# Per-parity completion semaphores for the x tile loads in the pre-LN graph-attention kernel (SP load path and VectorE statistics path)

A Trainium2 kernel in raw Bass, reviewed for correctness before it was run.

## The reference

~~~python
import numpy as np
import jax
import jax.numpy as jnp
def _softmax(x, axis=-1):
    return jax.nn.softmax(x, axis=axis)
def _gelu(x):
    return jax.nn.gelu(x, approximate=True)
def _silu(x):
    return jax.nn.silu(x)
def _sigmoid(x):
    return jax.nn.sigmoid(x)
def _layernorm(x, axis=-1, eps=1e-5):
    m = jnp.mean(x, axis=axis, keepdims=True)
    v = jnp.var(x, axis=axis, keepdims=True)
    return (x - m) / jnp.sqrt(v + eps)
def _scatter_add(tgt, idx, src, axis=0):
    return tgt.at[idx].add(src)
def _segment_sum(src, seg, n):
    return jax.ops.segment_sum(src, seg, n)
kernel_name = 'mk_adj_preln_d1_adj_1024_567e30'
def setup_inputs(seed: int = 0):
    np.random.seed(seed)
    _w = jnp.asarray
    def _rec_inputs():
        import jax
        import jax.numpy as jnp
        _gk = jax.random.key(seed)
        x = -0.0003929 + 0.9999 * jax.random.normal(jax.random.fold_in(_gk, 1), (32, 512, 1024), jnp.float32)
        _a = jax.random.bernoulli(jax.random.fold_in(_gk, 2), 0.0625, (512, 512))
        _a = jnp.logical_or(_a, jnp.swapaxes(_a, -1, -2))
        _a = jnp.logical_or(_a, jnp.eye(512, dtype=bool))
        _af = _a.astype(jnp.float32)
        _af = _af * jax.random.uniform(jax.random.fold_in(_gk, 3), (512, 512), jnp.float32, 0.05, 0.198159)
        adj = _af
        return x, adj
    x, adj = _rec_inputs()
    def _L0_gnn_setup():
        import jax, jax.numpy as jnp
        import numpy as np
        NEG_SLOPE = 0.01
        key = jax.random.key(seed)
        k1, k2, k3, k4, k5 = jax.random.split(key, 5)
        B, C, N, O = (32, 512, 1024, 512)
        x = jax.random.normal(k1, (B, C, N), dtype=jnp.float32)
        wq = jax.random.normal(k2, (C,), dtype=jnp.float32) * (1.0 / np.sqrt(C))
        wk = jax.random.normal(k3, (C,), dtype=jnp.float32) * (1.0 / np.sqrt(C))
        wm = jax.random.normal(k4, (O, C), dtype=jnp.float32) * (1.0 / np.sqrt(C))
        bm = jax.random.normal(k5, (O,), dtype=jnp.float32) * 0.01
        return {'x': x, 'wq': wq, 'wk': wk, 'wm': wm, 'bm': bm}
    _L0_gnn_all = _L0_gnn_setup()
    _L0_gnn_in = {k: v for k, v in _L0_gnn_all.items() if k in ('wq', 'wk', 'bm', )}
    del _L0_gnn_all
    return {
        "x": x,
        "adj": adj,
        "L0_gnn_wq": _L0_gnn_in["wq"],
        "L0_gnn_wk": _L0_gnn_in["wk"],
        "L0_gnn_bm": _L0_gnn_in["bm"],
    }
def reference(x, adj, L0_gnn_wq, L0_gnn_wk, L0_gnn_bm):
    import jax
    import jax.numpy as jnp
    def _L0_gnn_ref(x, wq, wk, wm, bm):
        import jax, jax.numpy as jnp
        import numpy as np
        NEG_SLOPE = 0.01
        q = jnp.einsum('c,bcn->bn', wq, x)
        k = jnp.einsum('c,bcn->bn', wk, x)
        scores = q[:, None, :] + k[:, :, None]
        scores = jnp.where(scores > 0, scores, NEG_SLOPE * scores)
        att = jax.nn.softmax(scores, axis=-1)
        agg = jnp.einsum('bcn,bmn->bcm', x, att)
        out = jnp.einsum('oc,bcm->bom', wm, agg) + bm[None, :, None]
        return jax.nn.relu(out)
    h = jnp.maximum(_layernorm(x, axis=-1), 0.0)
    x = x + _L0_gnn_ref(h, L0_gnn_wq, L0_gnn_wk, adj, L0_gnn_bm)
    return x
_drawn_inputs = setup_inputs
def setup_inputs(seed=0):
    import zlib
    import numpy as np
    out = dict(_drawn_inputs(seed))
    spreads = {}
    factors = {'L0_gnn_wq': 8.0, 'L0_gnn_wk': 8.0, 'L0_gnn_bm': 8.0}
    for name, (base, spread) in spreads.items():
        noise = np.random.default_rng([zlib.crc32(name.encode()), seed]).standard_normal(out[name].shape)
        drawn = base * np.exp(spread * noise) if base else spread * noise
        out[name] = jnp.asarray(drawn.astype(out[name].dtype))
    for name, factor in factors.items():
        out[name] = (out[name] * factor).astype(out[name].dtype)
    return out
~~~

## The kernel before

This version failed with a semaphore race:

~~~text
SemaphoreRace: DVE (I-1401) waits for semaphore $100 x_loaded0 >= 16, which can be met by SP (I-55) (incremented it to 16) and also by SP (I-59) (incremented it to 32): on hardware the wait may pass after either.
~~~

~~~python
import concourse.bass as bass
from concourse import mybir
from contextlib import ExitStack
def preln_graph_attention_kernel(
    nc: bass.Bass,
    x: bass.AP,
    adj: bass.AP,
    wq: bass.AP,
    wk: bass.AP,
    bm: bass.AP,
    out: bass.AP,
):
    f32, f16, bf16, u32 = mybir.dt.float32, mybir.dt.float16, mybir.dt.bfloat16, mybir.dt.uint32
    ALU = mybir.AluOpType
    ACT = mybir.ActivationFunctionType
    AX = mybir.AxisListType
    NB, C, N = x.shape
    O = adj.shape[0]
    P = 128
    CT, OT, NT = C // P, O // P, N // P
    MH = 512
    HALVES = N // MH
    GROUPS = HALVES * OT
    XS = 3
    OB = 4
    WC = O + 2
    WB = WC // 2
    EPS = 1e-5
    SLOPE = 0.01
    ATT_SCALE = 2.0 ** 15
    Z_CAP = 80.0
    MIN_SCALE = 2.0 ** -120
    EXPONENT_BITS = 0x7F800000
    q_dram = nc.dram_tensor("q_row", [N], f32).ap()
    ab_dram = nc.dram_tensor("ab_rows", [2, N], f32).ap()
    ctx = ExitStack()
    with ctx:
        def sb(name, shape, dt):
            return ctx.enter_context(nc.sbuf_tensor(name, shape, dt))
        def sem(name):
            return ctx.enter_context(nc.semaphore(name))
        x_sb = sb("x_sb", [P, XS, CT, N], f32)
        h_sb = sb("h_sb", [P, 2, CT, N], f16)
        y_sb = sb("y_sb", [P, 2, 2, NT, WC], f16)
        att_sb = sb("att_sb", [P, 2, HALVES, 2, NT, MH], f16)
        w_sb = sb("w_sb", [P, 2, CT, WC], f16)
        rows = sb("rows", [P, 2, N], f32)
        xn = sb("xn", [P, 2, N], f32)
        att_a = sb("att_a", [P, 2, MH], f32)
        att_f = sb("att_f", [P, 2, MH], f32)
        relu_out = sb("relu_out", [P, 2, MH], f32)
        unused = sb("unused", [P, N], bf16)
        stats = sb("stats", [P, CT, 2, 6], f32)
        mean_var = sb("mean_var", [P, CT, 2], f32)
        var_eps = sb("var_eps", [P, CT], f32)
        minus_half = sb("minus_half", [P, CT], f32)
        three_halves = sb("three_halves", [P, CT], f32)
        eps = sb("eps", [P, CT], f32)
        rs0 = sb("rs0", [P, CT], f32)
        rs1 = sb("rs1", [P, CT], f32)
        rs2 = sb("rs2", [P, CT], f32)
        rs3 = sb("rs3", [P, CT], f32)
        rstd = sb("rstd", [P, CT], f32)
        qk_col = sb("qk_col", [P, 2, NT], f32)
        qmax = sb("qmax", [P, 3], f32)
        z_col = sb("z_col", [P, 2, NT], f32)
        r_col = sb("r_col", [P, NT], f32)
        e_col = sb("e_col", [P, 2, NT], f32)
        den = sb("den", [P, NT], f32)
        rden = sb("rden", [P, NT], f32)
        ab_col = sb("ab_col", [P, 2, NT], f32)
        bias = sb("bias", [P, OT], f32)
        out_scale = sb("out_scale", [P, OT], f32)
        qk_scale = sb("qk_scale", [P, 2], f32)
        prep = att_sb[:, :, :, :, :, :].rearrange("p a b c d e -> p (a b c d e)").bitcast(f32)
        adj_f = prep[:, 0:OT * C].rearrange("p (o c) -> p o c", o=OT)
        adj_s = prep[:, OT * C:2 * OT * C].rearrange("p (o c) -> p o c", o=OT)
        qk_all = prep[:, 2 * OT * C:2 * OT * C + 2 * C].rearrange("p (j c) -> p j c", j=2)
        at = 2 * OT * C + 2 * C
        ident = prep[:, at:at + P]
        qk_w = prep[:, at + P:at + P + 2 * CT].rearrange("p (j c) -> p j c", j=2)
        qk_ws = prep[:, at + P + 8:at + P + 8 + 2 * CT].rearrange("p (j c) -> p j c", j=2)
        amax = prep[:, at + P + 16:at + P + 22]
        amax_g = prep[:, at + P + 24:at + P + 30]
        pow2 = prep[:, at + P + 32:at + P + 38]
        inv2 = prep[:, at + P + 40:at + P + 46]
        psY = ctx.enter_context(nc.psum_tensor("psY", [P, 2, 2, 512], f32))
        psO = ctx.enter_context(nc.psum_tensor("psO", [P, OB, MH], f32))
        x_loaded = [sem(f"x_loaded{o}") for o in range(CT)]
        x_stored = [sem(f"x_stored{o}") for o in range(OT)]
        s_w = sem("weights_loaded")
        s_prep = sem("prep_step")
        s_ident = sem("ident_ready")
        s_const = sem("const_ready")
        s_wT = sem("adj_transposed")
        s_whi = sem("w_hi_ready")
        s_w_ready = sem("w_ready")
        s_stats = sem("stats_ready")
        s_mv = sem("mean_var_ready")
        s_rs = sem("rstd_step")
        s_rstd = sem("rstd_ready")
        s_xn = sem("xn_ready")
        s_hhi = sem("h_hi_ready")
        s_h = sem("h_ready")
        s_ydone = sem("y_done")
        s_yhi = sem("y_hi_ready")
        s_y = sem("y_ready")
        s_qk = sem("qk_ready")
        s_qout = sem("q_in_dram")
        s_qbc = sem("q_spread")
        s_qmax = sem("qmax_step")
        s_z = sem("z_step")
        s_e = sem("e_ready")
        s_den = sem("den_ready")
        s_rden = sem("rden_ready")
        s_ab = sem("ab_ready")
        s_about = sem("ab_in_dram")
        s_abbc = sem("ab_spread")
        s_a = sem("att_a_ready")
        s_af = sem("att_f_ready")
        s_ahi = sem("att_hi_ready")
        s_att = sem("att_ready")
        s_odone = sem("out_done")
        s_relu = sem("out_bank_free")
        s_added = sem("relu_out_free")
        block = ctx.enter_context(nc.Block())
        def slots(eng, slot):
            slot(-1, 1)
            with eng.Fori(0, (NB - 2) // 2) as i:
                for par in range(2):
                    slot(eng.snap(2 * i + par), par)
            slot(NB - 2, 0)
            slot(NB - 1, 1)
        def last(s):
            return NB - 1 - s if isinstance(s, int) else 2
        def x_tile(eng, b, o, lo=0, hi=N):
            if isinstance(b, int):
                return x_sb[:, b % XS, o, lo:hi]
            return x_sb[:, bass.ds(b, 1), o, lo:hi]
        def x_slot(eng, b):
            return b if isinstance(b, int) else eng.snap(b % XS)
        @block.sync
        def _(sp):
            sp.dma_start(adj_f, adj.rearrange("(t p) c -> p t c", p=P)).then_inc(s_w, 16)
            for j, w in enumerate((wq, wk)):
                sp.dma_start(qk_all[:, j, :], w.rearrange("(a c) -> a c", a=1).broadcast_to([P, C])).then_inc(s_w, 16)
            def load_x(b, need_store):
                for o in range(CT):
                    if need_store is not None:
                        sp.wait_ge(x_stored[o], need_store)
                    src = x[b, o * P:(o + 1) * P, :] if isinstance(b, int) else \
                        x[bass.ds(b, 1), o * P:(o + 1) * P, :].rearrange("b p n -> p b n")
                    sp.dma_start(x_tile(sp, x_slot(sp, b), o), src).then_inc(x_loaded[o], 16)
            load_x(0, None)
            load_x(1, None)
            def slot(s, par):
                if last(s) >= 2 and not (isinstance(s, int) and s < 0):
                    load_x(s + 2, s * 16)
                if last(s) >= 1:
                    sp.wait_ge(s_qk, s + 2)
                    sp.dma_start(q_dram.rearrange("(p t) -> p t", t=NT), qk_col[:, 0, :]).then_inc(s_qout, 16)
                    sp.wait_ge(s_qout, (s + 2) * 16)
                    sp.wait_ge(s_att, (s + 1) * 2 * NT)
                    sp.dma_start(rows[:, 0, :], q_dram.rearrange("(a n) -> a n", a=1).broadcast_to([P, N]))\
                      .then_inc(s_qbc, 16)
                    sp.wait_ge(s_ab, s + 2)
                    sp.dma_start(ab_dram.rearrange("j (p t) -> p j t", t=NT), ab_col[:, :, :]).then_inc(s_about, 16)
                    sp.wait_ge(s_about, (s + 2) * 16)
                    sp.dma_start(rows[:, :, :],
                                 ab_dram.rearrange("(a j) n -> a j n", a=1).broadcast_to([P, 2, N]))\
                      .then_inc(s_abbc, 16)
                if not (isinstance(s, int) and s < 0):
                    xs = x_slot(sp, s)
                    for o in range(OT):
                        sp.wait_ge(s_added, s * GROUPS + (2 + GROUPS - OT + o + 1))
                        dst = out[s, o * P:(o + 1) * P, :] if isinstance(s, int) else \
                            out[bass.ds(s, 1), o * P:(o + 1) * P, :].rearrange("b p n -> p b n")
                        sp.dma_start(dst, x_tile(sp, xs, o)).then_inc(x_stored[o], 16)
            slots(sp, slot)
            for o in range(OT):
                sp.wait_ge(x_stored[o], 16 * NB)
        @block.gpsimd
        def _(pool):
            nc.gpsimd.memset(ident, 0.0).then_inc(s_ident, 1)
            nc.gpsimd.memset(minus_half[:, :], -0.5)
            nc.gpsimd.memset(three_halves[:, :], 1.5)
            nc.gpsimd.memset(eps[:, :], EPS).then_inc(s_const, 1)
            nc.gpsimd.memset(relu_out[:, 0, :], 0.0).then_inc(s_added, 1)
            nc.gpsimd.memset(relu_out[:, 1, :], 0.0).then_inc(s_added, 1)
            pool.wait_ge(s_ident, 1)
            nc.gpsimd.affine_select(out=ident, in_=ident, compare_op=ALU.not_equal, fill=1.0, base=0,
                                    pattern=[[-1, P]], channel_multiplier=1).then_inc(s_ident, 1)
            pool.wait_ge(s_const, 1)
            def inverse_root(b):
                pool.wait_ge(s_mv, b + 1)
                nc.gpsimd.tensor_tensor(var_eps[:, :], mean_var[:, :, 1], eps[:, :], ALU.add).then_inc(s_rs, 1)
                pool.wait_ge(s_rs, b * 6 + 1)
                nc.gpsimd.tensor_tensor(rs0[:, :], var_eps[:, :], minus_half[:, :], ALU.pow).then_inc(s_rs, 1)
                pool.wait_ge(s_rs, b * 6 + 2)
                nc.gpsimd.tensor_tensor(rs1[:, :], var_eps[:, :], rs0[:, :], ALU.mult).then_inc(s_rs, 1)
                pool.wait_ge(s_rs, b * 6 + 3)
                nc.gpsimd.tensor_tensor(rs2[:, :], rs1[:, :], rs0[:, :], ALU.mult).then_inc(s_rs, 1)
                pool.wait_ge(s_rs, b * 6 + 4)
                nc.gpsimd.tensor_tensor(rs3[:, :], rs2[:, :], minus_half[:, :], ALU.mult).then_inc(s_rs, 1)
                pool.wait_ge(s_rs, b * 6 + 5)
                nc.gpsimd.tensor_tensor(rs1[:, :], rs3[:, :], three_halves[:, :], ALU.add).then_inc(s_rs, 1)
                pool.wait_ge(s_rs, b * 6 + 6)
                nc.gpsimd.tensor_tensor(rstd[:, :], rs1[:, :], rs0[:, :], ALU.mult).then_inc(s_rstd, 1)
            inverse_root(0)
            def slot(s, par):
                if last(s) >= 2:
                    inverse_root(s + 2)
                if isinstance(s, int) and s < 0:
                    return
                xs = x_slot(pool, s)
                for g in range(GROUPS):
                    half, o = divmod(g, OT)
                    pool.wait_ge(s_relu, s * GROUPS + (CT + g + 1))
                    xt = x_tile(pool, xs, o, half * MH, (half + 1) * MH)
                    nc.gpsimd.tensor_tensor(xt, xt, relu_out[:, g % 2, :], ALU.add).then_inc(s_added, 1)
            slots(pool, slot)
        @block.scalar
        def _(act):
            act.dma_start(bias[:, :], bm.rearrange("(t p) -> p t", p=P), allow_slow_non_contiguous=True).then_inc(s_w, 16)
            for j, w in enumerate((wq, wk)):
                act.dma_start(qk_w[:, j, :], w.rearrange("(t p) -> p t", p=P), allow_slow_non_contiguous=True)\
                   .then_inc(s_w, 16)
            for c in range(CT):
                act.wait_ge(s_wT, c + 1)
                nc.scalar.activation(w_sb[:, 0, c, 0:O], psO[:, c, :], ACT.Copy).then_inc(s_whi, 1)
            def h_hi(b, o):
                act.wait_ge(s_xn, b * CT + (o + 1))
                nc.scalar.activation(h_sb[:, 0, o, :], xn[:, o % 2, :], ACT.Relu).then_inc(s_hhi, 1)
            def exps(b):
                act.wait_ge(s_z, b * 2 + 2)
                nc.scalar.activation(r_col[:, :], z_col[:, 1, :], ACT.Exp)
                nc.scalar.activation(e_col[:, 0, :], qk_col[:, 0, :], ACT.Exp, bias=qmax[:, 1:2])
                nc.scalar.activation(e_col[:, 1, :], qk_col[:, 0, :], ACT.Exp, bias=qmax[:, 2:3], scale=SLOPE)
                nc.scalar.activation(rows[:, 1, :], rows[:, 0, :], ACT.Exp, bias=qmax[:, 2:3], scale=SLOPE)
                nc.scalar.activation(rows[:, 0, :], rows[:, 0, :], ACT.Exp, bias=qmax[:, 1:2]).then_inc(s_e, 1)
            def a_part(b, half, t):
                i = half * NT + t
                if isinstance(b, int) and b == 0 and i < 2:
                    pass
                else:
                    act.wait_ge(s_af, b * 2 * NT + (i - 1))
                if t == 0:
                    act.wait_ge(s_abbc, b * 16 + 16)
                nc.scalar.activation(att_a[:, i % 2, :], rows[:, 0, half * MH:(half + 1) * MH], ACT.Copy,
                                     scale=e_col[:, 0, t:t + 1]).then_inc(s_a, 1)
            def att_hi(b, par, half, t):
                i = half * NT + t
                act.wait_ge(s_af, b * 2 * NT + (i + 1))
                nc.scalar.activation(att_sb[:, par, half, 0, t, :], att_f[:, i % 2, :], ACT.Copy)\
                  .then_inc(s_ahi, 1)
            def y_hi(b, par, t):
                act.wait_ge(s_ydone, b * NT + (t + 1))
                nc.scalar.activation(y_sb[:, par, 0, t, :].rearrange("p (j c) -> p j c", j=2),
                                     psY[:, t % 2, :, 0:WB], ACT.Copy).then_inc(s_yhi, 1)
            def relu(s, g):
                act.wait_ge(s_odone, s * GROUPS + (g + 1))
                act.wait_ge(s_added, s * GROUPS + (g + 1))
                nc.scalar.activation(relu_out[:, g % 2, :], psO[:, g % OB, :], ACT.Relu,
                                     bias=bias[:, g % OT:g % OT + 1],
                                     scale=out_scale[:, g % OT:g % OT + 1]).then_inc(s_relu, 1)
            for o in range(CT):
                h_hi(0, o)
            def slot(s, par):
                first = isinstance(s, int) and s < 0
                for t in range(NT):
                    if not first:
                        a_part(s, 1, t)
                        if t >= 1:
                            att_hi(s, par, 1, t - 1)
                    if last(s) >= 1:
                        y_hi(s + 1, 1 - par, t)
                if not first:
                    att_hi(s, par, 1, NT - 1)
                if last(s) >= 1:
                    exps(s + 1)
                if not first:
                    for g in range(3):
                        relu(s, g)
                if last(s) >= 2:
                    for o in range(CT):
                        h_hi(s + 2, o)
                if not first:
                    for g in range(3, 5):
                        relu(s, g)
                if last(s) >= 1:
                    for t in range(NT):
                        a_part(s + 1, 0, t)
                        if t >= 1:
                            att_hi(s + 1, 1 - par, 0, t - 1)
                        if t == 4 and not first:
                            relu(s, 5)
                    att_hi(s + 1, 1 - par, 0, NT - 1)
                elif not first:
                    relu(s, 5)
                if not first:
                    relu(s, 6)
                    relu(s, 7)
            slots(act, slot)
        @block.vector
        def _(dve):
            dve.wait_ge(s_w, 16 * 6)
            for o in range(OT):
                nc.vector.reduce_max(amax[:, o:o + 1], adj_f[:, o, :], AX.X, apply_absolute_value=True)
            for j in range(2):
                step = nc.vector.reduce_max(amax[:, OT + j:OT + j + 1], qk_all[:, j, :], AX.X,
                                            apply_absolute_value=True)
            step.then_inc(s_prep, 1)
            dve.wait_ge(s_prep, 1)
            nc.vector.tensor_scalar(amax_g, amax, MIN_SCALE, None, ALU.max).then_inc(s_prep, 1)
            dve.wait_ge(s_prep, 2)
            nc.vector.tensor_scalar(pow2.bitcast(u32), amax_g.bitcast(u32), EXPONENT_BITS, None,
                                    ALU.bitwise_and).then_inc(s_prep, 1)
            dve.wait_ge(s_prep, 3)
            nc.vector.reciprocal(inv2, pow2).then_inc(s_prep, 1)
            nc.vector.tensor_scalar(out_scale[:, :], pow2[:, 0:OT], 1.0 / ATT_SCALE, None, ALU.mult)
            nc.vector.tensor_copy(qk_scale[:, :], pow2[:, OT:OT + 2])
            dve.wait_ge(s_prep, 4)
            for o in range(OT):
                nc.vector.tensor_scalar(adj_s[:, o, :], adj_f[:, o, :], inv2[:, o:o + 1], None, ALU.mult)
            for j in range(2):
                step = nc.vector.tensor_scalar(qk_ws[:, j, :], qk_w[:, j, :], inv2[:, OT + j:OT + j + 1], None,
                                               ALU.mult)
            step.then_inc(s_prep, 1)
            dve.wait_ge(s_prep, 5)
            nc.vector.tensor_copy(w_sb[:, 0, :, O:WC].rearrange("p c j -> p j c"), qk_ws).then_inc(s_prep, 1)
            dve.wait_ge(s_prep, 6)
            nc.vector.tensor_tensor(w_sb[:, 1, :, O:WC].rearrange("p c j -> p j c"), qk_ws,
                                    w_sb[:, 0, :, O:WC].rearrange("p c j -> p j c"), ALU.subtract)
            for c in range(CT):
                dve.wait_ge(s_whi, c + 1)
                nc.vector.tensor_tensor(w_sb[:, 1, c, 0:O], psO[:, c, :], w_sb[:, 0, c, 0:O], ALU.subtract)\
                  .then_inc(s_relu, 1)
            def layer_stats(b):
                xs = x_slot(dve, b)
                for o in range(CT):
                    dve.wait_ge(x_loaded[o], b * 16 + 16)
                    for j in range(2):
                        step = nc.vector.bn_stats(stats[:, o, j, :],
                                                  x_tile(dve, xs, o, j * 512, (j + 1) * 512))
                step.then_inc(s_stats, 1)
                dve.wait_ge(s_stats, b + 1)
                dve.nop(nofuse=True)
                for o in range(CT):
                    step = nc.vector.bn_aggr(mean_var[:, o, :], stats[:, o, :, :].rearrange("p a b -> p (a b)"))
                step.then_inc(s_mv, 1)
            def layer_norm(b):
                xs = x_slot(dve, b)
                dve.wait_ge(s_rstd, b + 1)
                for o in range(CT + 1):
                    if o < CT:
                        nc.vector.tensor_scalar(xn[:, o % 2, :] if isinstance(b, int) else xn[:, o % 2:o % 2 + 1, :],
                                                x_tile(dve, xs, o), mean_var[:, o, 0:1], rstd[:, o:o + 1],
                                                ALU.subtract, ALU.mult).then_inc(s_xn, 1)
                    if o >= 1:
                        dve.wait_ge(s_hhi, b * CT + o)
                        nc.vector.scalar_tensor_tensor(h_sb[:, 1, o - 1, :], xn[:, (o - 1) % 2, :], 0.0,
                                                       h_sb[:, 0, o - 1, :], ALU.max, ALU.subtract)\
                          .then_inc(s_h, 1)
            def att_sum(b, half, t):
                i = half * NT + t
                if t == 0:
                    dve.wait_ge(s_abbc, b * 16 + 16)
                dve.wait_ge(s_a, b * 2 * NT + (i + 1))
                nc.vector.scalar_tensor_tensor(att_f[:, i % 2, :], rows[:, 1, half * MH:(half + 1) * MH],
                                               e_col[:, 1, t:t + 1], att_a[:, i % 2, :], ALU.mult, ALU.max)\
                  .then_inc(s_af, 1)
            def att_lo(b, par, half, t):
                i = half * NT + t
                dve.wait_ge(s_ahi, b * 2 * NT + (i + 1))
                nc.vector.tensor_tensor(att_sb[:, par, half, 1, t, :], att_f[:, i % 2, :],
                                        att_sb[:, par, half, 0, t, :], ALU.subtract).then_inc(s_att, 1)
            def y_lo(b, par, t):
                dve.wait_ge(s_ydone, b * NT + (t + 1))
                step = nc.vector.tensor_tensor(qk_col[:, :, t], psY[:, t % 2, 1, WB - 2:WB], qk_scale[:, :], ALU.mult)
                if t == NT - 1:
                    step.then_inc(s_qk, 1)
                dve.wait_ge(s_yhi, b * NT + (t + 1))
                nc.vector.tensor_tensor(y_sb[:, par, 1, t, :].rearrange("p (j c) -> p j c", j=2),
                                        psY[:, t % 2, :, 0:WB],
                                        y_sb[:, par, 0, t, :].rearrange("p (j c) -> p j c", j=2),
                                        ALU.subtract).then_inc(s_y, 1)
            def q_max(b):
                dve.wait_ge(s_qbc, b * 16 + 16)
                nc.vector.reduce_max(qmax[:, 0:1], rows[:, 0, :], AX.X).then_inc(s_qmax, 1)
                dve.wait_ge(s_qmax, b + 1)
                nc.vector.tensor_scalar(z_col[:, 0, :], qk_col[:, 1, :], qmax[:, 0:1], 1.0 - SLOPE,
                                        ALU.add, ALU.mult).then_inc(s_z, 1)
                nc.vector.tensor_scalar(qmax[:, 1:2], qmax[:, 0:1], -1.0, None, ALU.mult)
                nc.vector.tensor_scalar(qmax[:, 2:3], qmax[:, 0:1], -SLOPE, None, ALU.mult)
                dve.wait_ge(s_z, b * 2 + 1)
                nc.vector.tensor_scalar(z_col[:, 1, :], z_col[:, 0, :], Z_CAP, None, ALU.min).then_inc(s_z, 1)
            def denominators(b):
                dve.wait_ge(s_e, b + 1)
                for t in range(NT):
                    step = nc.vector.scalar_tensor_tensor(unused[:, :], rows[:, 0, :], r_col[:, t:t + 1],
                                                          rows[:, 1, :], ALU.mult, ALU.max,
                                                          accum_out=den[:, t:t + 1])
                step.then_inc(s_den, 1)
                dve.wait_ge(s_den, b + 1)
                nc.vector.reciprocal(rden[:, :], den[:, :]).then_inc(s_rden, 1)
                dve.wait_ge(s_rden, b + 1)
                nc.vector.tensor_scalar(ab_col[:, 1, :], rden[:, :], ATT_SCALE, None, ALU.mult)
                nc.vector.scalar_tensor_tensor(ab_col[:, 0, :], rden[:, :], ATT_SCALE, r_col[:, :],
                                               ALU.mult, ALU.mult).then_inc(s_ab, 1)
            layer_stats(0)
            layer_norm(0)
            def slot(s, par):
                first = isinstance(s, int) and s < 0
                for t in range(NT):
                    if not first:
                        att_sum(s, 1, t)
                        if t >= 1:
                            att_lo(s, par, 1, t - 1)
                    if last(s) >= 1:
                        y_lo(s + 1, 1 - par, t)
                if not first:
                    att_lo(s, par, 1, NT - 1)
                if last(s) >= 2:
                    layer_stats(s + 2)
                if last(s) >= 1:
                    q_max(s + 1)
                    denominators(s + 1)
                if last(s) >= 2:
                    layer_norm(s + 2)
                if last(s) >= 1:
                    for t in range(NT):
                        att_sum(s + 1, 0, t)
                        if t >= 1:
                            att_lo(s + 1, 1 - par, 0, t - 1)
                    att_lo(s + 1, 1 - par, 0, NT - 1)
            slots(dve, slot)
        @block.tensor
        def _(pe):
            pe.wait_ge(s_ident, 2)
            pe.wait_ge(s_prep, 5)
            for c in range(CT):
                for o in range(OT):
                    step = nc.tensor.transpose(psO[:, c, o * P:(o + 1) * P], adj_s[:, o, c * P:(c + 1) * P], ident)
                step.then_inc(s_wT, 1)
            pe.wait_ge(s_relu, CT)
            def y_gemm(b):
                for t in range(NT):
                    if not (isinstance(b, int) and b == 0 and t < 2):
                        pe.wait_ge(s_y, b * NT + (t - 1))
                    for c in range(CT):
                        if t == 0:
                            pe.wait_ge(s_h, b * CT + (c + 1))
                        for n, (hp, wp) in enumerate(((0, 0), (0, 1), (1, 0))):
                            for j in range(2):
                                step = nc.tensor.matmul(psY[:, t % 2, j, 0:WB], h_sb[:, hp, c, t:N:NT],
                                                        w_sb[:, wp, c, j * WB:(j + 1) * WB],
                                                        start=(c == 0 and n == 0), stop=(c == CT - 1 and n == 2))
                    step.then_inc(s_ydone, 1)
            def out_gemm(s, par):
                for g in range(GROUPS):
                    half, o = divmod(g, OT)
                    pe.wait_ge(s_relu, s * GROUPS + (g + 1))
                    for t in range(NT):
                        if g == 0:
                            pe.wait_ge(s_y, s * NT + (t + 1))
                        if o == 0:
                            pe.wait_ge(s_att, s * 2 * NT + (half * NT + t + 1))
                        for n, (yp, ap) in enumerate(((0, 0), (0, 1), (1, 0))):
                            step = nc.tensor.matmul(psO[:, g % OB, :], y_sb[:, par, yp, t, o * P:(o + 1) * P],
                                                    att_sb[:, par, half, ap, t, :],
                                                    start=(t == 0 and n == 0), stop=(t == NT - 1 and n == 2))
                    step.then_inc(s_odone, 1)
            def slot(s, par):
                if last(s) >= 1:
                    y_gemm(s + 1)
                if not (isinstance(s, int) and s < 0):
                    out_gemm(s, par)
            slots(pe, slot)
_INS = ['x', 'adj', 'L0_gnn_wq', 'L0_gnn_wk', 'L0_gnn_bm']
def kernel(**inputs):
    import numpy as _np
    import concourse.bacc as _bacc
    from concourse import mybir as _mybir
    from concourse.bass_utils import run_bass_kernel_spmd as _run
    nc = _bacc.Bacc("TRN2", target_bir_lowering=False, num_devices=1)
    arrays, args = {}, []
    for name in _INS:
        a = _np.ascontiguousarray(inputs[name])
        arrays[f"in_{name}_dram"] = a
        args.append(nc.dram_tensor(f"in_{name}_dram", a.shape, _mybir.dt.from_np(a.dtype), kind="ExternalInput").ap())
    shape = _np.shape(inputs['x'])
    args.append(nc.dram_tensor("out_0_dram", shape, _mybir.dt.float32, kind="ExternalOutput").ap())
    preln_graph_attention_kernel(nc, *args)
    r = _run(nc, [arrays], core_ids=[0])
    return r.results[0]["out_0_dram"]
~~~

## The change

The x loads run two batches ahead, so loads of two consecutive batches can be in flight together on one channel tile. The change gives every channel tile two load semaphores, one for even and one for odd batches. `load_x` increments the one that matches the batch's parity. `layer_stats` waits on the same one, with its threshold rescaled to the number of loads of that parity, so each wait names exactly one load.

~~~diff
--- before.py
+++ after.py
@@ -85,9 +85,9 @@
         pow2 = prep[:, at + P + 32:at + P + 38]
         inv2 = prep[:, at + P + 40:at + P + 46]
         psY = ctx.enter_context(nc.psum_tensor("psY", [P, 2, 2, 512], f32))
         psO = ctx.enter_context(nc.psum_tensor("psO", [P, OB, MH], f32))
-        x_loaded = [sem(f"x_loaded{o}") for o in range(CT)]
+        x_loaded = [[sem(f"x_loaded{o}_{p}") for p in range(2)] for o in range(CT)]
         x_stored = [sem(f"x_stored{o}") for o in range(OT)]
         s_w = sem("weights_loaded")
         s_prep = sem("prep_step")
         s_ident = sem("ident_ready")
@@ -143,20 +143,20 @@
         def _(sp):
             sp.dma_start(adj_f, adj.rearrange("(t p) c -> p t c", p=P)).then_inc(s_w, 16)
             for j, w in enumerate((wq, wk)):
                 sp.dma_start(qk_all[:, j, :], w.rearrange("(a c) -> a c", a=1).broadcast_to([P, C])).then_inc(s_w, 16)
-            def load_x(b, need_store):
+            def load_x(b, par, need_store):
                 for o in range(CT):
                     if need_store is not None:
                         sp.wait_ge(x_stored[o], need_store)
                     src = x[b, o * P:(o + 1) * P, :] if isinstance(b, int) else \
                         x[bass.ds(b, 1), o * P:(o + 1) * P, :].rearrange("b p n -> p b n")
-                    sp.dma_start(x_tile(sp, x_slot(sp, b), o), src).then_inc(x_loaded[o], 16)
-            load_x(0, None)
-            load_x(1, None)
+                    sp.dma_start(x_tile(sp, x_slot(sp, b), o), src).then_inc(x_loaded[o][par], 16)
+            load_x(0, 0, None)
+            load_x(1, 1, None)
             def slot(s, par):
                 if last(s) >= 2 and not (isinstance(s, int) and s < 0):
-                    load_x(s + 2, s * 16)
+                    load_x(s + 2, par, s * 16)
                 if last(s) >= 1:
                     sp.wait_ge(s_qk, s + 2)
                     sp.dma_start(q_dram.rearrange("(p t) -> p t", t=NT), qk_col[:, 0, :]).then_inc(s_qout, 16)
                     sp.wait_ge(s_qout, (s + 2) * 16)
@@ -334,12 +334,12 @@
             for c in range(CT):
                 dve.wait_ge(s_whi, c + 1)
                 nc.vector.tensor_tensor(w_sb[:, 1, c, 0:O], psO[:, c, :], w_sb[:, 0, c, 0:O], ALU.subtract)\
                   .then_inc(s_relu, 1)
-            def layer_stats(b):
+            def layer_stats(b, par):
                 xs = x_slot(dve, b)
                 for o in range(CT):
-                    dve.wait_ge(x_loaded[o], b * 16 + 16)
+                    dve.wait_ge(x_loaded[o][par], b * 8 + (16 - 8 * par))
                     for j in range(2):
                         step = nc.vector.bn_stats(stats[:, o, j, :],
                                                   x_tile(dve, xs, o, j * 512, (j + 1) * 512))
                 step.then_inc(s_stats, 1)
@@ -406,9 +406,9 @@
                 dve.wait_ge(s_rden, b + 1)
                 nc.vector.tensor_scalar(ab_col[:, 1, :], rden[:, :], ATT_SCALE, None, ALU.mult)
                 nc.vector.scalar_tensor_tensor(ab_col[:, 0, :], rden[:, :], ATT_SCALE, r_col[:, :],
                                                ALU.mult, ALU.mult).then_inc(s_ab, 1)
-            layer_stats(0)
+            layer_stats(0, 0)
             layer_norm(0)
             def slot(s, par):
                 first = isinstance(s, int) and s < 0
                 for t in range(NT):
@@ -420,9 +420,9 @@
                         y_lo(s + 1, 1 - par, t)
                 if not first:
                     att_lo(s, par, 1, NT - 1)
                 if last(s) >= 2:
-                    layer_stats(s + 2)
+                    layer_stats(s + 2, par)
                 if last(s) >= 1:
                     q_max(s + 1)
                     denominators(s + 1)
                 if last(s) >= 2:
~~~

## The check

The check is the build for the chip, then a run in the instruction-level simulator with its race detector on. The run must end, and the outputs must be finite and agree with the reference within bounds. The ways it can end:

A. it passes
B. a data race: two accesses to the same memory (SBUF, PSUM or DRAM) that nothing orders, a PSUM bank conflict among them
C. a semaphore race: a wait that different increments can meet, or an increment or clear that is not ordered with a wait and can change what the wait sees
D. deadlock or hang: instructions wait on each other for ever, whether the build finds the cycle, the simulator stops, or the run times out
E. NaN or inf turns up in an output or on the way
F. wrong values: finite, but they differ from the reference by more than the check allows
G. a read of memory that was never written or still holds another tile's data, or an access out of bounds
H. the build refuses the kernel: no space, an operand or instruction that the hardware rules do not allow, or a check of the builder such as low-precision accumulation
I. the chip stops the program with an error

## The review, before the run

**Load semaphores (changed).** `load_x(0, 0, None)` and `load_x(1, 1, None)` start the two parities. Slot s then loads batch s+2 with `par` = s mod 2, so parity always matches the batch.

The threshold `b * 8 + (16 - 8 * par)` gives 16, 16, 32, 32 for b = 0, 1, 2, 3, and 256 for b = 30 and 31. Each parity receives 16 loads of 16, which is 256.

It is enough that a second load of the same parity starts only after the previous wait has passed. SP issues batch s+2 in slot s, after `sp.wait_ge(s_qk, s + 2)` of slot s-1, which there means s_qk >= s+1. VectorE raises that in `y_lo(s)`, after its `layer_stats(s)` in slot s-2. Batch 2 therefore follows VectorE's wait for batch 0, and batch 3 follows its wait for batch 1. The reported ambiguity is closed.

**x_sb, three slots.** Batch s+2 reuses the slot of batch s-1. `x_stored[o] >= s*16` means that store has landed, and no later store is issued yet. The last three stores share a semaphore, but the final wait is for the full 512. GpSimd's in-place add follows s_relu, which is transitively after `layer_norm(s)`. Safe.

**Other DMA semaphores.** s_qout, s_qbc, s_about and s_abbc have one transfer in flight at a time. Each next issue on s_qbc or s_abbc is behind s_qk or s_ab from VectorE, which had waited on the previous one; SP itself waits on s_qout and s_about right after each issue.

**rows, e_col, ab_col, qk_col.** The q broadcast waits `s_att >= (s+1)*2*NT`, so every reader of the old rows is done. `exps` follows s_z and `denominators` follows s_e. ScalarE's own read of e_col is ordered through s_abbc. Safe.

**att_a, att_f, att_sb, y_sb, h_sb.** The wait `s_af >= b*16 + i-1` frees att_a. `att_lo(i-2)` precedes `att_sum(i)` and frees att_f. y_sb and att_sb alternate by parity, and ScalarE's relu of the previous batch proves the matmuls are done. h_sb is rewritten only after s_ydone for all eight t. The prep views over att_sb are dead by the first `att_hi`.

**Mixed-engine counts.** s_relu gets 4 from VectorE and then 8 per batch from ScalarE; PE's first wait for 4 precedes any ScalarE increment. s_added starts at 2. The thresholds in `relu`, the GpSimd adds and the stores match these counts.

**Progress.** In slot s, SP loads, does both broadcasts, then stores. VectorE needs the load before `q_max`. GpSimd needs s_mv before the adds, and ScalarE needs the adds from relu 2 onward. Slots -1, 30 and 31 drop matching work on every engine. No cycle found.

**PSUM, least trusted place.** PE reuse of psY is guarded by s_y, and reuse of psO by s_relu. One pair of accesses is unordered. `y_lo` reads `psY[:, t % 2, 1, WB - 2:WB]` after s_ydone alone. `y_hi` on ScalarE reads the same bank after the same s_ydone. Only the second VectorE read waits for s_yhi.

Both accesses are reads, so no value depends on their order. However, the Trainium skill's PSUM page states that ScalarE and VectorE reads colliding in one bank and quadrant raise a collision error on silicon. A detector that models read against read would stop at the first `y_lo`, which lies beyond the earlier failure. One that requires a write in the pair would not. The code does not close this suspicion.

**Numerics.** Row scaling by powers of two and fp16 high/low pairs keep about 22 bits. Attention scaled by 2^15 peaks near 32768, below the fp16 limit. Logits reach about 40, under Z_CAP = 80, so exp and the 1024-term sums stay finite. `accum_out` must sum the maxima, which is assumed. Every accumulation opens with `start` in its own bank.

**Build.** The change adds four semaphores (47 in all). The new threshold has the same kind of register arithmetic as before. SBUF is about 198 KiB plus small tiles per partition, unchanged.

A 0.59, B 0.24, C 0.05, D 0.03, E 0.01, F 0.04, G 0.01, H 0.02, I 0.01

Forecast: A

## The result

The version failed with a data race.

~~~text
RaceCondition: Single-core race (core 0)
WRITE(xn) without proper synchronization with prior op READ(xn) which is DVE instruction #38, but this WRITE is only synchronized with DVE instructions through #36.
Prior Instruction I-1422 : DVE TensorScalarPtr wait:S[h_hi_ready]>=1 out=[dt.float16@h_sb_set+4096:[[8192, 128], [1, 1024]]] in=[dt.float32@xn_set:[[2048, 128], [1, 1024]], 0, dt.float16@h_sb_set:[[8192, 128], [1, 1024]]] op0=AluOpType.max reverse0=False op1=AluOpType.subtract reverse1=False apply_transpose=False is_tensor_scalar_addr=False is_scalar_tensor_tensor=True is_tensor_tensor_scan=False negate_second_output=False  update:S[h_ready]++1
Current Instruction I-1423 : DVE TensorScalarPtr out=[dt.float32@xn_set:[[2048, 128], [1, 1024]]] in=[dt.float32@x_sb_set+2048:[[12288, 128], [1, 1024]], dt.float32@mean_var_set+4:[[8, 128], [1, 1]], dt.float32@rstd_set+2:[[4, 128], [1, 1]]] op0=AluOpType.subtract reverse0=False op1=AluOpType.mult reverse1=False apply_transpose=False is_tensor_scalar_addr=False is_scalar_tensor_tensor=False is_tensor_tensor_scan=False negate_second_output=False  update:S[xn_ready]++1
~~~

## The repair

A later version passed the same check. Against the failing version:

~~~diff
--- before.py
+++ after.py
@@ -49,7 +49,7 @@
         att_a = sb("att_a", [P, 2, MH], f32)
         att_f = sb("att_f", [P, 2, MH], f32)
         relu_out = sb("relu_out", [P, 2, MH], f32)
-        unused = sb("unused", [P, N], bf16)
+        unused = sb("unused", [P, 2, N], bf16)
         stats = sb("stats", [P, CT, 2, 6], f32)
         mean_var = sb("mean_var", [P, CT, 2], f32)
         var_eps = sb("var_eps", [P, CT], f32)
@@ -267,15 +267,17 @@
                 h_hi(0, o)
             def slot(s, par):
                 first = isinstance(s, int) and s < 0
-                for t in range(NT):
+                for t in range(0, NT, 2):
                     if not first:
                         a_part(s, 1, t)
-                        if t >= 1:
-                            att_hi(s, par, 1, t - 1)
+                        a_part(s, 1, t + 1)
+                        att_hi(s, par, 1, t)
                     if last(s) >= 1:
                         y_hi(s + 1, 1 - par, t)
-                if not first:
-                    att_hi(s, par, 1, NT - 1)
+                    if not first:
+                        att_hi(s, par, 1, t + 1)
+                    if last(s) >= 1:
+                        y_hi(s + 1, 1 - par, t + 1)
                 if last(s) >= 1:
                     exps(s + 1)
                 if not first:
@@ -288,13 +290,13 @@
                     for g in range(3, 5):
                         relu(s, g)
                 if last(s) >= 1:
-                    for t in range(NT):
+                    for t in range(0, NT, 2):
                         a_part(s + 1, 0, t)
-                        if t >= 1:
-                            att_hi(s + 1, 1 - par, 0, t - 1)
+                        a_part(s + 1, 0, t + 1)
+                        att_hi(s + 1, 1 - par, 0, t)
+                        att_hi(s + 1, 1 - par, 0, t + 1)
                         if t == 4 and not first:
                             relu(s, 5)
-                    att_hi(s + 1, 1 - par, 0, NT - 1)
                 elif not first:
                     relu(s, 5)
                 if not first:
@@ -351,21 +353,25 @@
             def layer_norm(b):
                 xs = x_slot(dve, b)
                 dve.wait_ge(s_rstd, b + 1)
-                for o in range(CT + 1):
-                    if o < CT:
+                for pair in range(0, CT, 2):
+                    for o in (pair, pair + 1):
+                        if not (isinstance(b, int) and b == 0 and o < 2):
+                            dve.wait_ge(s_h, b * CT + (o - 1))
                         nc.vector.tensor_scalar(xn[:, o % 2, :] if isinstance(b, int) else xn[:, o % 2:o % 2 + 1, :],
                                                 x_tile(dve, xs, o), mean_var[:, o, 0:1], rstd[:, o:o + 1],
                                                 ALU.subtract, ALU.mult).then_inc(s_xn, 1)
-                    if o >= 1:
-                        dve.wait_ge(s_hhi, b * CT + o)
-                        nc.vector.scalar_tensor_tensor(h_sb[:, 1, o - 1, :], xn[:, (o - 1) % 2, :], 0.0,
-                                                       h_sb[:, 0, o - 1, :], ALU.max, ALU.subtract)\
+                    for o in (pair, pair + 1):
+                        dve.wait_ge(s_hhi, b * CT + (o + 1))
+                        nc.vector.scalar_tensor_tensor(h_sb[:, 1, o, :], xn[:, o % 2, :], 0.0,
+                                                       h_sb[:, 0, o, :], ALU.max, ALU.subtract)\
                           .then_inc(s_h, 1)
             def att_sum(b, half, t):
                 i = half * NT + t
                 if t == 0:
                     dve.wait_ge(s_abbc, b * 16 + 16)
                 dve.wait_ge(s_a, b * 2 * NT + (i + 1))
+                if not (isinstance(b, int) and b == 0 and i < 2):
+                    dve.wait_ge(s_att, b * 2 * NT + (i - 1))
                 nc.vector.scalar_tensor_tensor(att_f[:, i % 2, :], rows[:, 1, half * MH:(half + 1) * MH],
                                                e_col[:, 1, t:t + 1], att_a[:, i % 2, :], ALU.mult, ALU.max)\
                   .then_inc(s_af, 1)
@@ -375,11 +381,10 @@
                 nc.vector.tensor_tensor(att_sb[:, par, half, 1, t, :], att_f[:, i % 2, :],
                                         att_sb[:, par, half, 0, t, :], ALU.subtract).then_inc(s_att, 1)
             def y_lo(b, par, t):
-                dve.wait_ge(s_ydone, b * NT + (t + 1))
+                dve.wait_ge(s_yhi, b * NT + (t + 1))
                 step = nc.vector.tensor_tensor(qk_col[:, :, t], psY[:, t % 2, 1, WB - 2:WB], qk_scale[:, :], ALU.mult)
                 if t == NT - 1:
                     step.then_inc(s_qk, 1)
-                dve.wait_ge(s_yhi, b * NT + (t + 1))
                 nc.vector.tensor_tensor(y_sb[:, par, 1, t, :].rearrange("p (j c) -> p j c", j=2),
                                         psY[:, t % 2, :, 0:WB],
                                         y_sb[:, par, 0, t, :].rearrange("p (j c) -> p j c", j=2),
@@ -397,11 +402,12 @@
             def denominators(b):
                 dve.wait_ge(s_e, b + 1)
                 for t in range(NT):
-                    step = nc.vector.scalar_tensor_tensor(unused[:, :], rows[:, 0, :], r_col[:, t:t + 1],
-                                                          rows[:, 1, :], ALU.mult, ALU.max,
-                                                          accum_out=den[:, t:t + 1])
-                step.then_inc(s_den, 1)
-                dve.wait_ge(s_den, b + 1)
+                    if not (isinstance(b, int) and b == 0 and t < 2):
+                        dve.wait_ge(s_den, b * NT + (t - 1))
+                    nc.vector.scalar_tensor_tensor(unused[:, t % 2, :], rows[:, 0, :], r_col[:, t:t + 1],
+                                                   rows[:, 1, :], ALU.mult, ALU.max,
+                                                   accum_out=den[:, t:t + 1]).then_inc(s_den, 1)
+                dve.wait_ge(s_den, b * NT + NT)
                 nc.vector.reciprocal(rden[:, :], den[:, :]).then_inc(s_rden, 1)
                 dve.wait_ge(s_rden, b + 1)
                 nc.vector.tensor_scalar(ab_col[:, 1, :], rden[:, :], ATT_SCALE, None, ALU.mult)
@@ -411,15 +417,17 @@
             layer_norm(0)
             def slot(s, par):
                 first = isinstance(s, int) and s < 0
-                for t in range(NT):
+                for t in range(0, NT, 2):
                     if not first:
                         att_sum(s, 1, t)
-                        if t >= 1:
-                            att_lo(s, par, 1, t - 1)
+                        att_sum(s, 1, t + 1)
+                        att_lo(s, par, 1, t)
                     if last(s) >= 1:
                         y_lo(s + 1, 1 - par, t)
-                if not first:
-                    att_lo(s, par, 1, NT - 1)
+                    if not first:
+                        att_lo(s, par, 1, t + 1)
+                    if last(s) >= 1:
+                        y_lo(s + 1, 1 - par, t + 1)
                 if last(s) >= 2:
                     layer_stats(s + 2, par)
                 if last(s) >= 1:
@@ -428,11 +436,11 @@
                 if last(s) >= 2:
                     layer_norm(s + 2)
                 if last(s) >= 1:
-                    for t in range(NT):
+                    for t in range(0, NT, 2):
                         att_sum(s + 1, 0, t)
-                        if t >= 1:
-                            att_lo(s + 1, 1 - par, 0, t - 1)
-                    att_lo(s + 1, 1 - par, 0, NT - 1)
+                        att_sum(s + 1, 0, t + 1)
+                        att_lo(s + 1, 1 - par, 0, t)
+                        att_lo(s + 1, 1 - par, 0, t + 1)
             slots(dve, slot)
         @block.tensor
         def _(pe):
~~~

## Which parts matter

Each of these was run through the same check:

- the repair without its part at lines 270 to 297 (from `for t in range(NT):`) of the failing version: passed the check
- the repair without its part at lines 414 to 435 (from `for t in range(NT):`) of the failing version: passed the check
- only the part of the repair at lines 52 to 52 (from `unused = sb("unused", [P, N], bf16)`) of the failing version: was refused by the build ("AssertionError: scalar_tensor_tensor free size mismatch: AP[0] has 2048 elements per partition, AP[1] has 1024 elements per partition /   line 436, in _: slots(dve, slot) /   line 128, in slots: slot(-1, 1)")
- only the part of the repair at lines 354 to 362 (from `for o in range(CT + 1):`) of the failing version: failed with a data race ("PsumBankConflict: PSUM bank conflict (core 0): Activation READ(psY) and the earlier DVE READ(psY) both use PSUM bank 1, partitions 0-31, and nothing orders them: the earlier instruction is DVE instruction #44 and engine Activation is only synchronized with DVE instructions through #43. Two engines may not access one 2048-byte PSUM bank within the same 32-partition quadrant at the same time, reads included and whether or not their bytes overlap (here partitions 0-127 on DVE and 0-127 on Activation): the bank is one single-ported RAM per partition and the ")
- only the part of the repair at lines 382 to 404 (from `dve.wait_ge(s_yhi, b * NT + (t + 1))`) of the failing version: was refused by the build ("IndexError: too many indices for AP: access pattern is 2-dimensional, but 3 were indexed /   line 436, in _: slots(dve, slot) /   line 128, in slots: slot(-1, 1)")
- the repair without its part at lines 52 to 52 (from `unused = sb("unused", [P, N], bf16)`) of the failing version: was refused by the build ("IndexError: too many indices for AP: access pattern is 2-dimensional, but 3 were indexed /   line 444, in _: slots(dve, slot) /   line 128, in slots: slot(-1, 1)")

## Why

**The fault.** `layer_norm` uses two `xn` buffers in turn. VectorE writes `xn[:, o % 2, :]` in trip o, and the `scalar_tensor_tensor` of trip o+1 reads that buffer back. Trip o+2 then overwrites it, with no wait between that read and the overwrite.

Count the call `layer_norm(0)`:

- Trip 0 writes buffer 0.
- Trip 1 writes buffer 1, passes `dve.wait_ge(s_hhi, b * CT + o)` with threshold 1, and reads buffer 0 into `h_sb[:, 1, 0, :]`. This is I-1422, which waits `S[h_hi_ready]>=1`.
- Trip 2 writes buffer 0 again. This is I-1423: its inputs are at `x_sb_set+2048`, `mean_var_set+4` and `rstd_set+2`, which are the offsets for o = 2.

I-1422 is VectorE instruction #38, so trip 1's write is #37 and trip 0's write is #36. The last wait VectorE passed was for s_hhi >= 1. ScalarE raised it in `h_hi(0, 0)` after s_xn >= 1, which #36 raised. What VectorE knows to be finished therefore ends at #36, as the message says. I-1422 does raise `s_h`, but nothing on VectorE waits on `s_h`. Being later on the same engine did not count as an ordering for the checker here.

By the same count, trip 3 overwrites buffer 1 without waiting for trip 2's read. The pattern recurs in every batch.

The change did not touch these lines. The earlier version stopped at I-1401, the wait in the statistics step, before reaching them. With that semaphore race gone, the run went on to the next fault.

**What removes it.** The repair adds `dve.wait_ge(s_h, b * CT + (o - 1))` before each write except the first two of batch 0. For b = 0 and o = 2 the threshold is 1, which is the completion of the read of buffer 0. For o = 3 it is 2. This is a cure: the read has completed before the write starts.

The same part regroups the loop in pairs, so that another VectorE instruction stands between a read and the wait on it. By the counts the wait alone would order this reuse in the old order too (not run). Applied alone, this part ended the xn report and the run reached a PSUM bank conflict on psY.

**The second fault.** After #38, the paired order has five more `layer_norm` instructions, #39 to #43. So #44 is the first `qk_col` product in `y_lo`, for t = 0. It reads psY after `s_ydone` alone, while `y_hi` reads the same bank on ScalarE. The repair puts the `s_yhi` wait ahead of that read.

**The remaining parts.**

- `att_sum` gains a wait on `s_att`. It addresses the same pattern on att_f: `att_lo(i-2)` reads a buffer that `att_sum(i)` overwrites, and in the half-0 loop only program order separates them. No run isolates this wait.
- `unused` gets two buffers and `denominators` gets waits on `s_den`. These address eight writes to one buffer with no waits between. The declaration and its use depend on each other: the build refuses either without the other. No run shows what the failing version would report there.
- Neither pairwise reordering, at lines 270 to 297 or at 414 to 435, is needed by itself: the repair passed without the one and without the other. Leaving out both together was not run.

## On a chip

Not settled by what is shown. The Trainium skill's VectorE page measures stale data for an unsynchronised read after a write on one engine, but reports nothing for this case, a write after a read; it describes a pipeline flush between operations, yet also says that a next operation that is not held starts earlier. The psY read pair behind it is different: the PSUM page reports such collisions raising an error on trn2 and mostly returning wrong data.

## The review in hindsight

The forecast of A was wrong, and the review missed the reported buffer. Its list "**att_a, att_f, att_sb, y_sb, h_sb.**" leaves out `xn`, which is reused every second trip in the same way.

The rule that would have cleared it is visible in the same paragraph: "`att_lo(i-2)` precedes `att_sum(i)` and frees att_f." That takes issue order on one engine for completion. The code argues against it: `q_max` and `denominators` put a wait between dependent VectorE instructions (`s_qmax`, `s_z`, `s_den`, `s_rden`). Asking who waits on `s_h` finds only PE, so trip 2's write of `xn` has nothing that covers trip 1's read.

The psY suspicion was sound. A later run reported that pair, reads included, as the next fault, so letter B was within reach. The review cited the skill page that says reads collide, noted that "The code does not close this suspicion", and still gave A 0.59. An open hazard backed by a page should have outweighed the hope that the detector ignores two reads.

The trace of the new load semaphores agrees with the runs: the semaphore race did not return, and the repaired version passed with those lines unchanged.

## What to carry to other kernels

In a kernel with hand-written semaphores, check every rotating buffer for reuse by compute instructions on the same engine as well as across engines: name the wait or the explicit drain that shows the last read finished before the next write, and do not accept program order in its place. A semaphore that the reader raises proves nothing to the later writer unless a wait of that writer depends on it, directly or through another engine. When a change clears the first report of a checker, review the code that the run had not yet reached, because the next fault may lie in untouched lines. Two engines that read one PSUM bank and quadrant need an ordering too.
